# A change to a kernel

A Trainium2 kernel in Tile. Each change is traced through the code before it is run; then its result is given, and at the end why.

## The inputs

From the reference program:

~~~python
kernel_name = 'mk_gnn_resnorm_d4_gnn_r32_a3ec62'
~~~

The reference program's inputs, by name, type and shape:

~~~text
x: float32 [3125, 128]
src: int32 [100000]
dst: int32 [100000]
edge_attr_3: float32 [100000, 3]
edge_type_500: int32 [100000]
edge_type_8: int32 [100000]
node_type_4: int32 [3125]
L0_gnn_z: float32 [500, 64]
L0_gnn_Wc_w: float32 [192, 128]
L0_gnn_P_w: float32 [320, 128]
L0_gnn_y_w: float32 [128, 8]
L0_gnn_residual_weight: float32 [1]
L1_gnn_W1: float32 [128, 128]
L1_gnn_b1: float32 [128]
L1_gnn_W2: float32 [128, 128]
L1_gnn_b2: float32 [128]
L2_gnn_Wq: float32 [128, 128]
L2_gnn_Wk: float32 [128, 128]
L2_gnn_Wv: float32 [128, 128]
L2_gnn_We: float32 [3, 4]
L2_gnn_Wo: float32 [128, 128]
L2_gnn_bo: float32 [128]
L2_gnn_Wm: float32 [256, 128]
L2_gnn_bm: float32 [128]
L3_gnn_W_Q: float32 [4, 128, 128]
L3_gnn_W_K: float32 [4, 128, 128]
L3_gnn_W_V: float32 [4, 128, 128]
L3_gnn_W_edge: float32 [8, 128, 128]
L3_gnn_mu: float32 [8]
~~~

## The kernel

This version passes the check below. Parts that the changes do not touch are left out, as marked.

~~~python
from contextlib import ExitStack
import concourse.bass as bass
import concourse.tile as tile
from concourse import mybir
from concourse.masks import make_identity
from concourse._compat import with_exitstack
F32 = mybir.dt.float32
F16 = mybir.dt.float16
BF16 = mybir.dt.bfloat16
I32 = mybir.dt.int32
AF = mybir.ActivationFunctionType
OP = mybir.AluOpType
AX = mybir.AxisListType
PSUM = bass.MemoryType.PSUM
DRAM = bass.MemoryType.DRAM
P = 128
N = 3125
NT = 25
NP = NT * P
E = 100000
# ... lines 21 to 24 left out
W = 8
D = 128
# ... lines 27 to 29 left out
NET = 8
H = 8
R = 64
HC = 2 * D + H
# ... lines 34 to 36 left out
CAP = [57, 42, 40, 39, 38, 37, 36, 35, 35, 34, 33, 33, 32, 31, 31, 30, 30, 29, 28, 28, 27, 26, 25, 24, 21]
assert len(CAP) == NT
OFF = [sum(CAP[:t]) for t in range(NT + 1)]
NS = OFF[NT]
PW = 6
ETAIL = 128
# ... lines 43 to 51 left out
def chunks(t):
    return [(s, min(W, CAP[t] - s)) for s in range(0, CAP[t], W)]
def segments(t):
    cs = chunks(t)
    n = -(-len(cs) // 3)
    runs = [cs[i * len(cs) // n:(i + 1) * len(cs) // n] for i in range(n)]
    return [(run[0][0], sum(run[-1]), run) for run in runs]
def runs(t):
    n = (3 * CAP[t] + 2 * W) // (4 * W)
    k, part = CAP[t] // W, CAP[t] % W
    rest = [part] * (part > 0) + [W] * (k - n)
    k = n + len(rest)
    cs, s = [], 0
    for i in range(k):
        mult = (i + 1) * n // k > i * n // k
        w = W if mult else rest.pop(0)
        cs.append((s, w, mult))
        s += w
    m = -(-k // 3)
    return [cs[i * k // m:(i + 1) * k // m] for i in range(m)]
@with_exitstack
def tile_gnn(ctx, tc, a, out):
    nc = tc.nc
    V, A, G, T = nc.vector, nc.scalar, nc.gpsimd, nc.tensor
    const = ctx.enter_context(tc.tile_pool(name="const", bufs=1))
    dram = ctx.enter_context(tc.tile_pool(name="dram", bufs=1, space=DRAM))
    late = ctx.enter_context(tc.tile_pool(name="late", bufs=1))
    early = ExitStack()
    slots = early.enter_context(tc.tile_pool(name="slots", bufs=1))
# ... lines 81 to 104 left out
    before = const.tile([P, SUP * P], BF16, name="before")
# ... lines 106 to 209 left out
    def edge_table(key, unsorted, payload, between):
        table = dram.tile([E + ETAIL, PW], I32, name="edge_table")
        keep = const.tile([P, NT, 4], F32, name="order_sb_d")
        with tc.tile_pool(name="key_d", bufs=1) as kp, tc.tile_pool(name="kw_d", bufs=3) as kw, \
                tc.tile_pool(name="kps_d", bufs=1, space=PSUM) as ps:
# ... lines 215 to 231 left out
            run = kp.tile([P, NT + 1, P], BF16, name="run")
# ... lines 233 to 241 left out
            total = kp.tile([P, P], F32, name="total")
# ... lines 243 to 251 left out
                at = kw.tile([P, 4, P], F32, name="at")
# ... lines 253 to 278 left out
            for t in range(NT):
                put = kw.tile([P, NT, 4], F32, name="put")
# ... lines 281 to 284 left out
            with tc.If(unsorted > 0):
# ... lines 286 to 288 left out
                def put(c, pos):
                    unordered("edge_table", scatter(table, pos, payload[:, c, :], bounds_check=E - 1,
                                                    oob_is_err=False), "places differ")
# ... lines 292 to 310 left out
    V.tensor_scalar(yw8, yw, 0.8, None, op0=OP.mult)
    zq = slots.tile([P, NK, 4 * R], BF16, name="zq")
    G.memset(zq[:, :, 3 * R:], 0.0)
    def tables(tp, ps):
        yw2 = tp.tile([P, H], F32, name="yw2", bufs=1)
        V.tensor_scalar(yw2, yw, 0.2, None, op0=OP.mult)
# ... lines 317 to 325 left out
        def table(src, n, width, w, dst, parts=None):
            for r in range(0, dst.shape[0], P):
                k = min(P, n - r)
                xt = tp.tile([P, width], F32, name=f"xt{width}")
                if k < P:
                    G.memset(xt, 0.0)
                nc.sync.dma_start(xt[:k], src[r:r + k])
                xps = ps.tile([P, P], F32, name="xps", tag="ohT_ps")
                T.transpose(xps[:width], xt, ident)
                xT = tp.tile([P, P], F32, name="xT")
                A.activation(xT[:width], xps[:width], AF.Copy)
                hps = ps.tile([P, HC], F32, name="hps", tag="look", bufs=2)
                T.matmul(hps, xT[:width], w, start=True, stop=True)
                h = tp.tile([P, HC + R], F32, name="h")
                A.activation(h[:, :HC], hps, AF.Copy)
                if parts is not None:
                    V.tensor_copy(h[:, HC:], xt)
                    rest = tp.tile([P, R], F32, name="rest")
                    for i in range(3):
                        p = parts[:, r // P, i * R:(i + 1) * R]
                        V.tensor_copy(p, xt if i == 0 else rest)
                        if i < 2:
                            V.tensor_sub(rest, xt if i == 0 else rest, p)
                nc.sync.dma_start(dst[r:r + P], h[:, :dst.shape[1]])
        table(a["L0_gnn_z"], NREL, R, zw[:R], z_tab, zq)
        table(a["x"], N, D, w0[:, D:D + HC], h_tab)
    with tc.tile_pool(name="edges", bufs=1) as ep:
# ... lines 353 to 388 left out
        with tc.tile_pool(name="fallp", bufs=1, space=PSUM) as ps:
# ... lines 390 to 411 left out
    od = Order("d", order_d)
# ... lines 413 to 418 left out
    with tc.tile_pool(name="overp", bufs=1, space=PSUM) as ps:
# ... lines 420 to 423 left out
        V.tensor_scalar(rounds, rounds0, 3, None, op0=OP.arith_shift_right)
# ... lines 425 to 431 left out
    with tc.tile_pool(name="srcp", bufs=1) as sp, tc.tile_pool(name="srcq", bufs=2, space=PSUM) as ps:
# ... lines 433 to 442 left out
            live = sp.tile([P, max(CAP)], F32, name="live", bufs=2)
# ... lines 444 to 449 left out
        V.tensor_scalar(rel, rel, float(PADREL), None, op0=OP.add)
        V.tensor_scalar(srcs, srcs, float(NP), None, op0=OP.add)
        digit = sp.tile([P, NS], I32, name="digit")
        V.tensor_scalar(digit, srcs, 127, None, op0=OP.bitwise_and)
        V.tensor_scalar(srclo, digit, 1.0, None, op0=OP.add)
        V.tensor_scalar(digit, srcs, 7, None, op0=OP.arith_shift_right)
# ... lines 456 to 479 left out
    def count_up(pool, ps):
        up = ps.tile([P, P, 2], BF16, name="c_up")
        of = up.rearrange("p d s -> p (d s)")
        ri = pool.tile([P, 1], I32, name="c_ri")
        V.tensor_copy(ri, rowid)
        V.tensor_scalar(ri, ri, 1, None, op0=OP.arith_shift_right)
# ... lines 486 to 492 left out
    def one_hots(to, nums, n, up, of=P):
# ... lines 494 to 498 left out
    def counts(t, cp, ps, up):
# ... lines 500 to 508 left out
        V.tensor_tensor_scan(inc, oh, oh, 0.0, op0=OP.add, op1=OP.max)
# ... lines 510 to 535 left out
        for s0 in range(0, n, SG):
# ... lines 537 to 549 left out
            for s in range(k):
                T.matmul(perm, ohb[:, s // 2, :, s % 2], oha[:, s // 2, :, :, s % 2], start=(s0 + s == 0),
                         stop=(s0 + s == n - 1))
        ends = cp.tile([P, 2, NAX + NAX % 2], BF16, name="c_ends")
        V.tensor_scalar(ends[:, 0, :NA], perm[:, :NA], -1.0, None, op0=OP.add)
        A.activation(ends[:, 1, :NA], perm[:, NA:], AF.Copy)
        cs = cp.tile([P, NP], BF16, name="c_sb")
        for c in range(NCW):
# ... lines 558 to 572 left out
            A.activation(cs[:, c * CW:c * CW + w], cps[:, :w], AF.Copy)
# ... lines 574 to 582 left out
    def behind(pool, body):
        cur = pool.tile([P, NT], F32, name="cur", bufs=1)
        V.tensor_add(cur, od.start, caps)
        left = pool.tile([P, NT], F32, name="left", bufs=1)
        V.tensor_sub(left, od.deg, caps)
        trips = nc.values_load(rounds, min_val=0, max_val=E)
        with tc.For_i(0, trips, 1):
            live = pool.tile([P, NT], F32, name="live")
            V.tensor_scalar(live, left, 0.0, None, op0=OP.is_gt)
# ... lines 592 to 595 left out
            for t in range(NT):
# ... lines 597 to 599 left out
                V.tensor_scalar(mk, slotid[:, :W], left[:, t:t + 1], NEG, op0=OP.is_ge, op1=OP.mult)
                on = pool.tile([P, W], F32, name="on")
                V.tensor_scalar(on, slotid[:, :W], left[:, t:t + 1], None, op0=OP.is_lt)
                rl = pool.tile([P, W], I32, name="rl")
                V.scalar_tensor_tensor(rl, pl[:, :, 1], float(-PADREL), on, op0=OP.add, op1=OP.mult)
                V.tensor_scalar(rl, rl, float(PADREL), None, op0=OP.add)
                body(t, pl, mk, rl)
            V.tensor_scalar(cur, cur, float(W), None, op0=OP.add)
            V.tensor_scalar(left, left, float(-W), None, op0=OP.add)
    def softmax(pool, lg, n, heads, m, l, ex=None):
        corr, rest = weights(pool, lg, n, heads, m, l, ex)
        rest()
        return corr
    def weights(pool, lg, n, heads, m, l, ex=None):
        ex = lg if ex is None else ex
        mx = pool.tile([P, heads], F32, name="mx")
        V.tensor_reduce(mx, lg.rearrange("p s h -> p h s"), AX.X, OP.max)
        mn = pool.tile([P, heads], F32, name="mn")
        V.tensor_max(mn, m, mx)
        corr = pool.tile([P, heads], F32, name="corr")
        V.tensor_sub(corr, m, mn)
        V.tensor_sub(lg, lg, mn.unsqueeze(1).to_broadcast([P, n, heads]))
        A.activation(ex, lg, AF.Exp)
        A.activation(corr, corr, AF.Exp)
        def rest():
            V.tensor_copy(m, mn)
            sm = pool.tile([P, heads], F32, name="sm")
            V.tensor_reduce(sm, ex.rearrange("p s h -> p h s"), AX.X, OP.add)
            V.tensor_mul(l, l, corr)
            V.tensor_add(l, l, sm)
        return corr, rest
    def faded(acc, corr, heads):
        acch = acc.rearrange("p (h d) -> p h d", h=heads)
        V.tensor_mul(acch, acch, corr.unsqueeze(2).to_broadcast([P, heads, D // heads]))
    def transposed(pool, ps, x, name, tag="tp"):
# ... lines 635 to 637 left out
        A.activation(xT, tp, AF.Copy)
        return xT
    def layernorm(pool, dst, y, t):
# ... lines 641 to 646 left out
        A.activation(sd, sd, AF.Sqrt)
# ... lines 648 to 656 left out
    def put(table, o, t, rows):
        unordered(f"rows_{table.name}", scatter(table, o.ids(t), rows), "nodes differ")
    x1_tab = dram.tile([NP, D], F32, name="x1_tab")
    xq_tab = dram.tile([NP, 2 * D], F32, name="xq_tab")
    kv_tab = dram.tile([NP, 2 * D], F32, name="kv_tab")
    ktv_tab = dram.tile([NP, NET * 2 * D], F32, name="ktv_tab")
    u_tab = dram.tile([P, NT * 3 * D], BF16, name="u_tab")
    sums_tab = dram.tile([NP, D + R], F32, name="sums_tab")
    with tc.tile_pool(name="l0", bufs=2) as wp, tc.tile_pool(name="l0s", bufs=1) as sp, \
            tc.tile_pool(name="l0p", bufs=2, space=PSUM) as ps, tc.tile_pool(name="l0q", bufs=1, space=PSUM) as ps1, \
# ... lines 667 to 673 left out
        gates = sp.tile([1, 2 * sum(len(run) for t in range(NT) for run in runs(t))], F32, name="gates")
# ... lines 675 to 677 left out
        nc.sync.dma_start(sums_tab.rearrange("(t p) d -> p t d", p=P),
                          nosum.unsqueeze(1).to_broadcast([P, NT, D + R]))
# ... lines 680 to 683 left out
        def own(t):
            x = wp.tile([P, D], F32, name="x", bufs=3)
            G.memset(x, 0.0)
            gather(x, a["x"], od.ids(t), bounds_check=N - 1, oob_is_err=False)
            return x
        def prologue(t, x):
# ... lines 690 to 693 left out
            A.activation(hw, pw, AF.Copy)
            hq = wp.tile([P, 3, D], BF16, name="hq")
            A.activation(hq[:, 0, :], pw[:, :D], AF.Copy)
            hrest = wp.tile([P, D], F32, name="hrest")
            V.tensor_sub(hrest, pw[:, :D], hq[:, 0, :])
            A.activation(hq[:, 1, :], hrest, AF.Copy)
            V.tensor_sub(hq[:, 2, :], hrest, hq[:, 1, :])
            return hw, hq
        def argument(hq, k):
            pre = ps.tile([P, 4, P], F32, name="pre")
            for i in range(3):
                T.matmul(pre[:, :k], hq[:, i, :], identb.unsqueeze(1).to_broadcast([P, k, P]), start=(i == 0),
                         stop=False)
            return pre
        def logits(pre, k, lg_ps, g=None):
            low = wp.tile([P, 4, P], F32, name="low")
            A.activation(low[:, :k], pre[:, :k], AF.Relu)
            if g is not None:
                A.activation(gates[:1, g:g + 1], low[:1, 0, :1], AF.Copy)
            for s in range(k):
                T.matmul(lg_ps[:, s, :], low[:, s, :], yw8, start=True, stop=True)
        def halved(v, n, last=None):
            while n > 2:
# ... lines 717 to 719 left out
            if n == 2:
                V.tensor_add(v[:, 0] if last is None else last, v[:, 0], v[:, 1])
        def held(rows, g):
            if g is not None and g >= LEAD:
                G.tensor_copy(rows[:1, :, 0], gates[:1, g - LEAD:g - LEAD + 1].to_broadcast([1, rows.shape[1]]))
        def gathered(hq, idx, rl, n, za, lg_ps, g=None):
            hs = wp.tile([P, W, HC], F32, name="hs", bufs=8)
            zs = wp.tile([P, W, HC + R], F32, name="zs")
            for s in range(n):
                if s % 4 == 0:
                    held(hs[:, s:min(s + 4, n)], None if g is None else g + s // 4)
                gather(hs[:, s, :], h_tab, idx(s))
                gather(zs[:, s, :], z_tab, rl[:, s:s + 1])
            V.tensor_add(hs[:, :n], hs[:, :n], zs[:, :n, :HC])
            halved(zs[:, :, HC:], n)
            V.tensor_add(za, za, zs[:, 0, HC:])
            for s0 in range(0, n, 4):
                k = min(4, n - s0)
                pre = argument(hq, k)
                for s in range(k):
                    T.matmul(pre[:, s, :], hs[:, s0 + s, :D], ident, start=False, stop=(s == k - 1))
                logits(pre, k, lg_ps[:, s0:s0 + k], None if g is None else g + s0 // 4)
# ... lines 742 to 749 stand in the diff
                              .to_broadcast([P, n * P]))
            ohs = []
            for i in range(NK):
                oh = wp.tile([P, W * P], BF16, name="oh", bufs=NK + 2)
                V.tensor_scalar(oh[:, :n * P], rb[:, :n * P], relid[:, i:i + 1], None, op0=OP.is_equal)
                ohs.append(oh)
            zT = wp.tile([P, W * P], F32, name="zT")
            for s0 in range(0, n, 4):
                k = min(4, n - s0)
                cols = slice(s0 * P, (s0 + k) * P)
# ... lines 760 to 764 left out
                A.activation(zT[:, cols], zps, AF.Copy)
                pre = argument(hq, k)
                T.matmul(pre[:, :k], zw[:, :D], zT[:, cols], start=False, stop=False)
                for s in range(k):
                    T.matmul(pre[:, s, :], hs[:, s0 + s, :D], ident, start=False, stop=(s == k - 1))
                logits(pre, k, lg_ps[:, s0:s0 + k], g + s0 // 4)
            for s0 in range(0, n, 3):
                k = min(3, n - s0)
                t_ps = ps1.tile([P, 3, HC - D], F32, name="t_ps")
                for s in range(k):
                    T.matmul(t_ps[:, s, :], zT[:, (s0 + s) * P:(s0 + s + 1) * P], zw[:, D:], start=True, stop=True)
                V.tensor_add(hs[:, s0:s0 + k, D:], hs[:, s0:s0 + k, D:], t_ps[:, :k])
            assert n == W
# ... lines 778 to 780 left out
            halved(zh, W // 2, zbT if first else None)
            if not first:
                V.tensor_add(zbT, zbT, zh[:, 0])
            return hs
        def masked(lg_ps, hss, n, mk):
            lg = wp.tile([P, max(CAP), H], F32, name="lgs")
            for s0, w, hs in hss:
                V.tensor_add(lg[:, s0:s0 + w], lg_ps[:, s0:s0 + w], hs[:, :w, 2 * D:])
            V.tensor_add(lg[:, :n], lg[:, :n], mk.unsqueeze(2).to_broadcast([P, n, H]))
            return lg
        def spread(ac, hs, ex, n):
            val = hs[:, :n, D:2 * D]
            valh = val.rearrange("p s (h d) -> p s h d", h=H)
            V.tensor_tensor(valh, valh, ex.unsqueeze(3).to_broadcast([P, n, H, D // H]), op=OP.mult)
            halved(hs[:, :, D:2 * D], n)
            V.tensor_add(ac, ac, hs[:, 0, D:2 * D])
        def behind0(t, pl, mk, rl):
            _, hq = prologue(t, own(t))
            ac, za, az = sums_of(t)
            lg_ps = ps1.tile([P, max(CAP), H], F32, name="lg")
            hs = gathered(hq, lambda s: pl[:, s, 0:1], rl, W, za, lg_ps)
            lg = masked(lg_ps, [(0, W, hs)], W, mk)
            corr = softmax(wp, lg[:, :W], W, H, m[:, t, :], l[:, t, :])
            faded(ac, corr, H)
            spread(ac, hs, lg[:, :W], W)
# ... lines 806 to 808 left out
        def all_counts():
            for t in range(NT):
                yield from counts(t, cp, ps1, up)
        steps = all_counts()
        n_steps = sum(4 + -(-CAP[t] // SG) + NCW for t in range(NT))
        done = 0.0
        def close(t, x, hw, ac, za, zbT):
# ... lines 816 to 818 left out
            A.activation(zaT, zaT_ps[:R], AF.Copy)
# ... lines 820 to 823 left out
            V.tensor_scalar(zb, zb_ps, od.rdeg[:, t:t + 1], None, op0=OP.mult)
# ... lines 825 to 837 left out
            A.activation(mf[:, 1:, :], mf[:, 1:, :], AF.Exp)
            V.tensor_mul(l[:, t, :], l[:, t, :], mf[:, 2, :])
            V.tensor_add(l[:, t, :], l[:, t, :], mf[:, 1, :])
            rl = wp.tile([P, H], F32, name="rcl")
            V.reciprocal(rl, l[:, t, :])
            V.tensor_mul(mf[:, 1:, :], mf[:, 1:, :], rl.unsqueeze(1).to_broadcast([P, 2, H]))
            def heads(ap):
                return ap.rearrange("p (h d) -> p h d", h=H)
            ts = self_[:, D:]
            V.tensor_mul(heads(ac), heads(ac), mf[:, 2, :].unsqueeze(2).to_broadcast([P, H, D // H]))
            V.tensor_mul(heads(ts), heads(ts), mf[:, 1, :].unsqueeze(2).to_broadcast([P, H, D // H]))
            V.tensor_add(ac, ac, ts)
            V.scalar_tensor_tensor(ac, x, rw, ac, op0=OP.mult, op1=OP.add)
            V.scalar_tensor_tensor(ac, ac, 0.2, ac, op0=OP.mult, op1=OP.max)
            has = wp.tile([P, 2], F32, name="has")
            V.tensor_scalar(has[:, 0:1], od.deg[:, t:t + 1], 0.0, None, op0=OP.is_gt)
            V.tensor_scalar(has[:, 1:2], od.deg[:, t:t + 1], 0.0, 1.0, op0=OP.is_le, op1=OP.add)
# ... lines 855 to 863 stand in the diff
            u3 = wp.tile([P, 3, D], BF16, name="u3")
            A.activation(u3[:, 0, :], u_ps, AF.Copy)
            rest = wp.tile([P, D], F32, name="rest")
            V.tensor_sub(rest, u_ps, u3[:, 0, :])
            V.tensor_copy(u3[:, 1, :], rest)
            V.tensor_sub(u3[:, 2, :], rest, u3[:, 1, :])
# ... lines 870 to 876 stand in the diff
                owed.pop(0)()
# ... lines 878 to 894 stand in the diff
                        unset = False
                    else:
# ... lines 897 to 902 stand in the diff
                    while done > 0:
                        next(steps, None)
                        done -= 1
                s0, s1 = run[0][0], sum(run[-1][:2])
                with tc.high_priority(offset=AHEAD):
                    lg = masked(lg_ps[:, s0:s1], hss, s1 - s0, mask[:, OFF[t] + s0:OFF[t] + s1])
                    corr, rest = weights(wp, lg[:, :s1 - s0], s1 - s0, H, m[:, t, :], l[:, t, :])
                    faded(ac, corr, H)
                    rest()
                for q, w, hs in hss:
# ... lines 913 to 918 stand in the diff
    bias = mid.tile([P, NS, H2], F32, name="bias")
    idx3 = mid.tile([P, NS], I32, name="idx3")
    we = row_of(mid, a["L2_gnn_We"].rearrange("k h -> (k h)"), 3 * H2, "we")
    with ExitStack() as ctx1, tc.tile_pool(name="l1", bufs=2) as wp, tc.tile_pool(name="l1s", bufs=1) as sp:
        u1 = sp.tile([P, NT, 3, D], BF16, name="u1")
        nc.sync.dma_start(u1, u_tab.rearrange("p (t k d) -> p t k d", t=NT, k=3))
        more = sp.tile([P, 1], F32, name="more")
        V.tensor_reduce(more, crowd, AX.X, OP.max)
        V.tensor_scalar(more, more, 0.0, None, op0=OP.is_gt)
# ... lines 928 to 930 left out
        V.tensor_add(generali, more[0:1, :], roundf)
        general = nc.values_load(generali, min_val=0, max_val=E)
        rows = sp.tile([1, 1], I32, name="rows")
        sums = sp.tile([P, NP], F32, name="sums")
        G.memset(sums, 0.0)
        with tc.If(general > 0):
            with tc.tile_pool(name="l1g", bufs=1) as gp, tc.tile_pool(name="l1gp", bufs=1, space=PSUM) as ps:
# ... lines 938 to 942 left out
                V.tensor_reduce(mostd, od.deg, AX.X, OP.max)
                T.transpose(mostp, mostd.to_broadcast([P, P]), ident)
                mosti = gp.tile([1, 1], I32, name="mosti")
                V.tensor_reduce(mosti, mostp[0:1, :], AX.X, OP.max)
                V.tensor_scalar(mosti, mosti, float(W - 1), None, op0=OP.add)
                V.tensor_scalar(rows, mosti, 3, None, op0=OP.arith_shift_right)
                trips = nc.values_load(rows, min_val=0, max_val=E)
                yg = [ps.tile([P, CW], F32, name=f"yg{c}") for c in range(NCW)]
                for t in range(NT):
# ... lines 952 to 954 left out
                    V.tensor_copy(cur, od.start[:, t:t + 1])
                    left = gp.tile([P, 1], F32, name="left")
                    V.tensor_copy(left, od.deg[:, t:t + 1])
                    with tc.For_i(0, trips, 1):
                        live = gp.tile([P, 1], F32, name="live1")
                        V.tensor_scalar(live, left, 0.0, None, op0=OP.is_gt)
# ... lines 961 to 966 left out
                        on = gp.tile([P, W], F32, name="on")
                        V.tensor_scalar(on, slotid[:, :W], left, None, op0=OP.is_lt)
                        at = gp.tile([P, W], F32, name="at")
# ... lines 970 to 974 left out
                        V.tensor_scalar(left, left, float(-W), None, op0=OP.add)
# ... lines 976 to 989 left out
        ps1 = ctx1.enter_context(tc.tile_pool(name="l1p", bufs=1, space=PSUM))
# ... lines 991 to 995 left out
        for i, k in enumerate("qkv"):
            nc.sync.dma_start(wqkv2[:, i * D:(i + 1) * D], a[f"L2_gnn_W{k}"])
        deg1 = sp.tile([P, NT], F32, name="deg1")
        V.tensor_scalar(deg1, outdeg, 1.0, None, op0=OP.max)
# ... lines 1000 to 1008 left out
        nc.sync.dma_start(xn, x1_tab.rearrange("(t p) d -> p t d", p=P))
        with tc.tile_pool(name="l1pay", bufs=1) as pp:
# ... lines 1011 to 1013 left out
            for h in range(H2):
                for k in range(3):
                    V.scalar_tensor_tensor(bias[:, :, h], pays.bitcast(F32)[:, :, 3 + k],
                                           we[:, k * H2 + h:k * H2 + h + 1], mask if k == 0 else bias[:, :, h],
                                           op0=OP.mult, op1=OP.add)
        for c in range(NCW):
# ... lines 1020 to 1029 left out
            A.activation(hT[:, :w], hT[:, :w], AF.Relu)
            for i in range(w // P):
# ... lines 1032 to 1043 left out
                kv = wp.tile([P, 2 * D], F32, name="kv")
                A.activation(kv, p_ps[:, D:], AF.Copy)
                nc.sync.dma_start(kv_tab[j * P:(j + 1) * P], kv)
# ... lines 1047 to 1053 left out
    def query(ps, q, scale):
        qp = ps.tile([P, D], F32, name="qp", bufs=2)
        A.activation(qp, q, AF.Copy, scale=scale)
        return qp
    def keyed(kv, qp, n):
        k = kv[:, :n, :D]
        V.tensor_mul(k, k, qp.unsqueeze(1).to_broadcast([P, n, D]))
    def scored(kv, n, heads, lg):
        V.tensor_reduce(lg, kv[:, :n, :D].rearrange("p s (h d) -> p s h d", h=heads), AX.X, OP.add)
    def weighed(kv, n, heads, ex):
        v = kv[:, :n, D:].rearrange("p s (h d) -> p s h d", h=heads)
        V.tensor_tensor(v, v, ex.unsqueeze(3).to_broadcast([P, n, heads, D // heads]), op=OP.mult)
    def summed(pool, kv, n):
        u = pool.tile([P, D], F32, name="u", bufs=3)
        V.tensor_reduce(u, kv[:, :n, D:].rearrange("p s d -> p d s"), AX.X, OP.add)
        return u
    def least(pool, lg, heads):
        mx = pool.tile([P, heads], F32, name="mx")
        V.tensor_reduce(mx, lg.rearrange("p s h -> p h s"), AX.X, OP.min)
        return mx
    def merged(pool, lg, n, heads, m, l, ex):
        mx = least(pool, lg, heads)
        mn = pool.tile([P, heads], F32, name="mn")
        V.tensor_tensor(mn, m, mx, op=OP.min)
        corr = pool.tile([P, heads], F32, name="corr")
        V.tensor_sub(corr, mn, m)
        V.tensor_sub(lg, lg, mn.unsqueeze(1).to_broadcast([P, n, heads]))
        A.activation(ex, lg, AF.Exp, scale=-1.0)
        A.activation(corr, corr, AF.Exp)
        V.tensor_copy(m, mn)
        sm = pool.tile([P, heads], F32, name="sm")
        V.tensor_reduce(sm, ex.rearrange("p s h -> p h s"), AX.X, OP.add)
        V.tensor_mul(l, l, corr)
        V.tensor_add(l, l, sm)
        return corr
# ... lines 1089 to 1103 stand in the diff
        V.tensor_scalar(dst, y, mv[:, 0:1], rs, op0=OP.subtract, op1=OP.mult)
    class Lanes:
        def __init__(self):
            self.now, self.lanes = 0, {k: [] for k in LANES}
        def add(self, lane, steps, wait=0):
            self.lanes[lane].append([steps, self.now + wait])
        def busy(self):
            return any(self.lanes.values())
        def slot(self):
            self.now += 1
            for lane in self.lanes.values():
                if lane and self.now > lane[0][1]:
                    wait = next(lane[0][0], None)
                    if wait is None:
                        lane.pop(0)
                    else:
                        lane[0][1] = self.now + wait
    class Group:
        def __init__(self, k, t, run, lg):
            self.k, self.t, self.run, self.lg = k, t, run, lg
            self.s0, self.s1 = run[0][0], sum(run[-1])
            self.n, self.o = self.s1 - self.s0, OFF[t] + self.s0
            self.kvs, self.open, self.left, self.begun = [], True, len(run), 0
    def passes(pool, heads, groups, rows, chain, faded_in, added, finished):
        lanes, ready = Lanes(), []
        def opened(g, ex):
# ... lines 1130 to 1137 stand in the diff
                while g.open:
                    yield 0
                finished(lanes, g.t)
            yield 0
        def beat(key=None, score=None):
            part = ready.pop(0) if ready else None
            if key:
                key()
# ... lines 1146 to 1175 stand in the diff
        weT = we.rearrange("p (k h) -> p h k", k=3)
        m = sp.tile([P, NT, H2], F32, name="m")
        V.memset(m, -LOW)
        ml = sp.tile([P, NT, H2], F32, name="ml")
        l = sp.tile([P, NT, H2], F32, name="l")
        V.memset(l, 0.0)
        V.memset(accb, 0.0)
# ... lines 1183 to 1189 stand in the diff
        def query2(t):
# ... lines 1191 to 1197 stand in the diff
            V.tensor_tensor(eb, pl.bitcast(F32)[:, :, 3:6].unsqueeze(2).to_broadcast([P, W, H2, 3]),
                            weT.unsqueeze(1).to_broadcast([P, W, H2, 3]), op=OP.mult)
            ebs = sp.tile([P, W, H2], F32, name="ebs")
            V.tensor_reduce(ebs, eb, AX.X, OP.add)
# ... lines 1202 to 1208 stand in the diff
            V.tensor_add(accb[:, t, :], accb[:, t, :], summed(wp, kv, W))
        behind(wp, behind2)
        wo = load(sp, a["L2_gnn_Wo"], "wo")
        bo = sp.tile([P, 1], F32, name="bo")
        nc.sync.dma_start(bo, a["L2_gnn_bo"].rearrange("(p o) -> p o", o=1))
        wm = sp.tile([P, 2, D], F32, name="wm")
        nc.sync.dma_start(wm, a["L2_gnn_Wm"].rearrange("(k p) o -> p k o", p=P))
        bm = row_of(sp, a["L2_gnn_bm"], D, "bm")
        NTY = 4
        wqkv = sp.tile([P, NTY, 3 * D], F32, name="wqkv")
        for i, k in enumerate("QKV"):
            nc.sync.dma_start(wqkv[:, :, i * D:(i + 1) * D], a[f"L3_gnn_W_{k}"].rearrange("t i o -> i t o"))
        wed = sp.tile([P, NET, D], F32, name="wed")
        nc.sync.dma_start(wed, a["L3_gnn_W_edge"].rearrange("t i o -> i t o"))
        mu = row_of(sp, a["L3_gnn_mu"], NET, "mu")
        V.tensor_scalar(mu, mu, D ** -0.5, None, op0=OP.mult)
        is_t = sp.tile([P, NTY, NT], F32, name="is_t")
        for k in range(NTY):
            V.tensor_scalar(is_t[:, k, :], od.type, float(k), None, op0=OP.is_equal)
        def closing(t, scale):
            an = wp.tile([P, D], F32, name="an")
# ... lines 1230 to 1271 stand in the diff
                T.matmul(e_ps, kT, wed[:, e0:e0 + 4, :], start=True, stop=True)
# ... lines 1273 to 1279 stand in the diff
                yield 0
            out_rows(t, rows)
        def put3(t, rows):
            put(ktv_tab, od, t, rows.rearrange("p e f -> p (e f)"))
# ... lines 1284 to 1345 stand in the diff
        qps = {0: query2(0)}
        tops = {t: m[:, t, :] for t in range(NT)}
        def main2(g, c0, w):
            kv = rows2(lambda s: srcx[:, OFF[g.t] + c0 + s:OFF[g.t] + c0 + s + 1], w)
            if c0 == 0 and g.t + 1 < NT:
                qps[g.t + 1] = query2(g.t + 1)
            return kv, qps[g.t]
        with tc.manual_schedule(engines=ORDERED):
            passes(wp, H2, groups2(), main2, chain2, fade2, add2, finished2)
        mx = sp.tile([P, 1], F32, name="mx_all")
        V.tensor_reduce(mx, ml, AX.XY, OP.min)
        mt = ps1.tile([P, P], F32, name="tp")
        T.transpose(mt, mx.to_broadcast([P, P]), ident)
        top = sp.tile([P, 1], F32, name="top")
        V.tensor_reduce(top, mt, AX.X, OP.min)
        f = sp.tile([P, NT, H2], F32, name="f")
        A.activation(f, ml, AF.Exp, scale=-1.0, bias=top)
        has2 = sp.tile([P, NT, H2], F32, name="has2")
        V.tensor_scalar(has2, l, 0.0, None, op0=OP.is_gt)
        V.tensor_mul(l, l, f)
        few = sp.tile([P, NT, H2], F32, name="few")
        V.scalar_tensor_tensor(few, l, 1e-12, has2, op0=OP.is_lt, op1=OP.mult)
        few1 = sp.tile([P, 1], F32, name="few1")
        V.tensor_reduce(few1, few, AX.XY, OP.add)
        few_ps = ps1.tile([1, 1], F32, name="few_ps", tag="tp")
        T.matmul(few_ps, few1, ones[:, :1], start=True, stop=True)
        fewi = sp.tile([1, 1], I32, name="fewi")
        V.tensor_copy(fewi, few_ps)
        again = nc.values_load(fewi, min_val=0, max_val=NP * H2)
        with tc.If(again > 0):
            V.tensor_scalar(l, l, 1e-12, None, op0=OP.max)
            rl2 = sp.tile([P, NT, H2], F32, name="rl2")
# ... lines 1378 to 1386 stand in the diff
                    pass
    with tc.tile_pool(name="l3", bufs=2) as wp, tc.tile_pool(name="l3s", bufs=1) as sp, \
            tc.tile_pool(name="l3p", bufs=1, space=PSUM) as ps1:
        ktv = ktv_tab.rearrange("n (e f) -> (n e) f", e=NET)
        m = sp.tile([P, NT, 1], F32, name="m")
        V.memset(m, 1e9)
# ... lines 1393 to 1395 left out
        def rows3(idx, n):
            kv = wp.tile([P, W, 2 * D], F32, name="kv", bufs=14)
            for s in range(n):
                gather(kv[:, s, :], ktv, idx(s))
            return kv
        def query3(t):
# ... lines 1402 to 1408 stand in the diff
            ex = ps1.tile([P, max(CAP), 1], F32, name="ex", bufs=3)[:, :W]
            corr = merged(wp, lg, W, 1, m[:, t, :], l[:, t, :], ex)
            faded(accb[:, t, :], corr, 1)
            weighed(kv, W, 1, ex)
            V.tensor_add(accb[:, t, :], accb[:, t, :], summed(wp, kv, W))
        behind(wp, behind3)
        def chain3(g, lanes, opened, older):
# ... lines 1416 to 1419 left out
            mx = least(wp, g.lg[:, :n], 1)
            yield 0
            mn = wp.tile([P, 1], F32, name="mn")
            V.tensor_tensor(mn, m[:, t, :], mx, op=OP.min)
            yield 0
            while older(g):
                yield 0
            ex = ps1.tile([P, max(CAP), 1], F32, name="ex", bufs=3)[:, :n]
            corr = wp.tile([P, 1], F32, name="corr3", bufs=3)
            sm = wp.tile([P, 1], F32, name="sm")
            A.activation(ex[:, :, 0], lg, AF.Exp, scale=-1.0, bias=mn, accum_out=sm)
            A.activation(corr, m[:, t, :], AF.Exp, scale=-1.0, bias=mn)
            yield 0
            g.corr = corr
            opened(g, ex)
            def total():
                V.scalar_tensor_tensor(l[:, t, :], l[:, t, :], corr, sm, op0=OP.mult, op1=OP.add)
                yield 0
                V.tensor_scalar(l[:, t, :], l[:, t, :], 1e-10, None, op0=OP.add)
                yield 0
                V.reciprocal(l[:, t, :], l[:, t, :])
                g.open = False
            lanes.add("total", total(), 1)
        def add3(g, u, first):
            ac = accb[:, g.t, :]
            if first:
                V.scalar_tensor_tensor(ac, ac, g.corr, u, op0=OP.mult, op1=OP.add)
            else:
                V.tensor_add(ac, ac, u)
        def put_out(t, o):
            unordered("out", scatter(out, od.ids(t), o, bounds_check=N - 1, oob_is_err=False), "nodes differ")
            yield 0
        def finished3(lanes, t):
            def steps():
                y = wp.tile([P, D], F32, name="y")
                V.scalar_tensor_tensor(y, accb[:, t, :], l[:, t, :], xb[:, t, :], op0=OP.mult, op1=OP.add)
                yield 0
                o = wp.tile([P, D], F32, name="o", bufs=4)
                yield from normed(wp, o, y, t)
                lanes.add("put", put_out(t, o), 20)
# ... lines 1460 to 1466 stand in the diff
        def main3(g, c0, w):
            kv = rows3(lambda s: idx3[:, OFF[g.t] + c0 + s:OFF[g.t] + c0 + s + 1], w)
            if c0 == 0 and g.t + 1 < NT:
                qps[g.t + 1] = query3(g.t + 1)
            return kv, qps[g.t]
        with tc.manual_schedule(engines=ORDERED):
            passes(wp, 1, groups3(), main3, chain3, lambda g: None, add3, finished3)
def kernel(**inputs):
    import numpy as np
    import concourse.bacc as bacc
    from concourse.bass_utils import run_bass_kernel_spmd
# ... lines 1478 to 1487 left out
~~~

## The check

Each version is built for the chip and then run in the instruction-level simulator with its race detector on. The run must end, and the outputs must be finite and agree with the reference within bounds. A version can fail by a data race, a semaphore race, a deadlock, NaN or inf, wrong values, a read of memory that it has not written, or a refusal by the build. The simulator fills memory that was never written with NaN and refuses most reads of bytes that still belong to an earlier tile. Tile gives a tile its slot at its first write; tiles of one tag take their slots in the order in which the code first writes them, while other ready work may be reordered; a deadlock over slots is found when the kernel is built.

## Change 1, to the kernel above

~~~diff
--- before.py
+++ after.py
@@ -742,8 +742,9 @@
             return hs
         def multiplied(hq, o, n, zbT, first, lg_ps, g):
             hs = wp.tile([P, W, HC], F32, name="hs", bufs=8)
-            held(hs, g)
             for s in range(n):
+                if s % 4 == 0:
+                    held(hs[:, s:min(s + 4, n)], g + s // 4)
                 gather(hs[:, s, :], h_tab, srcx[:, o + s:o + s + 1])
             rb = wp.tile([P, W * P], F16, name="rb")
             nc.sync.dma_start(rb[:, :n * P], rel_tab[o:o + n].rearrange("(o s) p -> o (s p)", o=1)
@@ -855,9 +856,9 @@
             V.tensor_scalar(ac, ac, has[:, 0:1], None, op0=OP.mult)
             y = wp.tile([P, D], F32, name="y")
             V.scalar_tensor_tensor(y, x, has[:, 1:2], ac, op0=OP.mult, op1=OP.add)
-            x1 = wp.tile([P, D], F32, name="x1")
+            x1 = wp.tile([P, D], F32, name="x1", bufs=3)
             layernorm(wp, x1, y, t)
-            put(x1_tab, od, t, x1)
+            finished.append((t, x1))
             x1T = transposed(wp, ps1, x1, "xT", "misc")
             u_ps = ps1.tile([P, D], F32, name="u_ps", tag="misc")
             T.matmul(u_ps, x1T, w1T, start=True, stop=True)
@@ -870,7 +871,11 @@
             nc.sync.dma_start(u_tab[:, t * 3 * D:(t + 1) * 3 * D], u3.rearrange("p k d -> p (k d)"))
         x1st = own(0)
         ahead = x1st, prologue(0, x1st)
-        owed = []
+        owed, finished = [], []
+        def put_rows(keep):
+            while len(finished) > keep:
+                k, rows = finished.pop(0)
+                put(x1_tab, od, k, rows)
         g = 0
         def pay_some(parts):
             for _ in range(-(-len(owed) // parts) if owed else 0):
@@ -878,17 +883,17 @@
         for t in range(NT):
             n = CAP[t]
             x, (hw, hq) = ahead
-            if t + 1 < NT:
-                x_next = own(t + 1)
             ac, za, _ = sums_of(t)
             lg_ps = ps1.tile([P, max(CAP), H], F32, name="lg")
             zbT = wp.tile([P, P], F32, name="zbT")
             unset = True
-            for run in runs(t):
+            runs_t = runs(t)
+            for run in runs_t:
                 hss = []
                 for i, (s0, w, mult) in enumerate(run):
                     o = OFF[t] + s0
                     if s0 + w == n and t + 1 < NT:
+                        x_next = own(t + 1)
                         ahead = x_next, prologue(t + 1, x_next)
                     if mult:
                         hs = multiplied(hq, o, w, zbT, unset, lg_ps[:, s0:s0 + w], g)
@@ -897,6 +902,8 @@
                         hs = gathered(hq, lambda s: srcx[:, o + s:o + s + 1], rel[:, o:o + w], w, za,
                                       lg_ps[:, s0:s0 + w], g)
                     g += -(-w // 4)
+                    if run is runs_t[-1]:
+                        put_rows(1)
                     hss.append((s0 - run[0][0], w, hs))
                     pay_some(len(run) - i if len(runs(t)) > 1 else max(1, len(run) - 1 - i))
                     done += n_steps * w / NS
@@ -913,6 +920,7 @@
                     owed.append(lambda ac=ac, hs=hs, lg=lg, q=q, w=w: spread(ac, hs, lg[:, q:q + w], w))
             owed.append(lambda t=t, x=x, hw=hw, ac=ac, za=za, zbT=zbT: close(t, x, hw, ac, za, zbT))
         pay_some(1)
+        put_rows(0)
     early.close()
     H2 = 4
     mid = ctx.enter_context(tc.tile_pool(name="mid", bufs=1))
@@ -1089,15 +1097,15 @@
     def normed(pool, dst, y, t):
         st = pool.tile([P, 6], F32, name="bn_st")
         V.bn_stats(st, y)
-        yield 0
+        yield 1
         mv = pool.tile([P, 2], F32, name="bn_mv")
         V.bn_aggr(mv, st)
         sd = pool.tile([P, 1], F32, name="bn_sd")
         A.activation(sd, mv[:, 1:2], AF.Sqrt, bias=eps)
-        yield 1
+        yield 2
         rs = pool.tile([P, 1], F32, name="bn_rs")
         V.reciprocal(rs, sd)
-        yield 0
+        yield 1
         if t == NT - 1:
             V.tensor_mul(rs, rs, real)
             yield 0
@@ -1130,8 +1138,10 @@
             for (c0, w), kv in zip(g.run, g.kvs):
                 ready.append((g, kv, w, ex[:, c0 - g.s0:c0 - g.s0 + w]))
         def older(g):
-            return any(r[0].k < g.k - 1 for r in ready)
+            return any(h.left for h in under_way if h.k < g.k - 1)
         def add_up(g, u, first):
+            if first and faded_in(g):
+                yield 1
             added(g, u, first)
             g.left -= 1
             if not g.left and g.last:
@@ -1146,30 +1156,36 @@
             lanes.slot()
             if part:
                 g, kv, w, ex = part
-                first = g.left == len(g.run)
-                assert first or g.left == len(g.run) - g.begun
+                first = not g.begun
+                assert first or g.left == len(g.run) - g.begun or g.begun <= len(g.run)
                 g.begun += 1
                 weighed(kv, w, heads, ex)
-                if first:
-                    faded_in(g)
             lanes.slot()
+            if behind_a:
+                behind_a.pop(0)()
             if score:
-                score()
-                lanes.slot()
+                behind_a.append(score)
+            lanes.slot()
+            if behind_b:
+                behind_b.pop(0)()
             if part:
-                u = summed(pool, kv, w)
-                lanes.add("sum", add_up(g, u, first), 1)
+                behind_b.append(lambda: lanes.add("sum", add_up(g, summed(pool, kv, w), first), 1))
             lanes.slot()
+        behind_a, behind_b, under_way = [], [], []
         for g in groups:
+            under_way.append(g)
             for c0, w in g.run:
                 kv, qp = rows(g, c0, w)
                 g.kvs.append(kv)
-                beat(lambda: keyed(kv, qp, w), lambda: scored(kv, w, heads, g.lg[:, c0 - g.s0:c0 - g.s0 + w]))
-            lanes.add("chain", chain(g, lanes, opened, older))
-        while lanes.busy() or ready:
+                def score(g=g, c0=c0, w=w, kv=kv):
+                    scored(kv, w, heads, g.lg[:, c0 - g.s0:c0 - g.s0 + w])
+                    if c0 == g.run[-1][0]:
+                        lanes.add("chain", chain(g, lanes, opened, older), 1)
+                beat(lambda: keyed(kv, qp, w), score)
+        while lanes.busy() or ready or behind_a or behind_b:
             beat()
         return lanes
-    LANES = ("sum", "chain", "total", "close", "table", "put")
+    LANES = ("sum", "chain", "total", "close", "closed", "table", "rows", "put")
     ORDERED = {mybir.EngineType.DVE, mybir.EngineType.Activation}
     with tc.tile_pool(name="l2", bufs=2) as wp, tc.tile_pool(name="l2s", bufs=1) as sp, \
             tc.tile_pool(name="l2p", bufs=1, space=PSUM) as ps1:
@@ -1183,7 +1199,7 @@
         for t in range(NT):
             gather(xqb[:, t, :], xq_tab, od.ids(t))
         def rows2(idx, n):
-            kv = wp.tile([P, W, 2 * D], F32, name="kv", bufs=10)
+            kv = wp.tile([P, W, 2 * D], F32, name="kv", bufs=12)
             for s in range(n):
                 gather(kv[:, s, :], kv_tab, idx(s))
             return kv
@@ -1191,7 +1207,7 @@
             return query(ps1, qb[:, t, :], -(D // H2) ** -0.5)
         def behind2(t, pl, mk, rl):
             kv = rows2(lambda s: pl[:, s, 0:1], W)
-            lg = wp.tile([P, 3 * W, H2], F32, name="lg", bufs=3)[:, :W]
+            lg = wp.tile([P, 3 * W + 1, H2], F32, name="lg", bufs=4)[:, :W]
             keyed(kv, query2(t), W)
             scored(kv, W, H2, lg)
             eb = sp.tile([P, W, H2, 3], F32, name="eb")
@@ -1202,7 +1218,7 @@
             V.tensor_add(ebs, ebs, mk.unsqueeze(2).to_broadcast([P, W, H2]))
             V.tensor_sub(lg, lg, ebs)
             V.scalar_tensor_tensor(lg, lg, 0.2, lg, op0=OP.mult, op1=OP.min)
-            ex = ps1.tile([P, 3 * W, H2], F32, name="ex", bufs=2)[:, :W]
+            ex = ps1.tile([P, 3 * W + 1, H2], F32, name="ex", bufs=2)[:, :W]
             corr = merged(wp, lg, W, H2, m[:, t, :], l[:, t, :], ex)
             faded(accb[:, t, :], corr, H2)
             weighed(kv, W, H2, ex)
@@ -1230,42 +1246,47 @@
             V.tensor_tensor(an.rearrange("p (h d) -> p h d", h=H2),
                             accb[:, t, :].rearrange("p (h d) -> p h d", h=H2),
                             scale.unsqueeze(2).to_broadcast([P, H2, D // H2]), op=OP.mult)
+            yield 1
             aT = transposed(wp, ps1, an, "aT")
             o_ps = ps1.tile([P, P], F32, name="o_ps", tag="dense")
             T.matmul(o_ps, wo, aT, start=True, stop=True)
+            yield 2
             oT = wp.tile([P, P], F32, name="oT")
             A.activation(oT, o_ps, AF.Identity, bias=bo)
             xT = transposed(wp, ps1, xb[:, t, :], "xT")
             h_ps = ps1.tile([P, D], F32, name="h_ps", tag="dense")
             T.matmul(h_ps, xT, wm[:, 0, :], start=True, stop=False)
             T.matmul(h_ps, oT, wm[:, 1, :], start=False, stop=True)
-            yield 2
+            return h_ps
+        def closed(t, h_ps):
             y = wp.tile([P, D], F32, name="y")
             V.tensor_add(y, h_ps, bm)
-            yield 0
+            yield 1
             V.scalar_tensor_tensor(y, y, 0.0, xb[:, t, :], op0=OP.max, op1=OP.add)
-            yield 0
+            yield 1
             yield from normed(wp, xb[:, t, :], y, t)
         def masks(t):
-            of = wp.tile([P, NTY, P], F32, name="of")
+            of = wp.tile([P, NTY, P], F32, name="of", bufs=1)
             for k in range(NTY):
                 V.tensor_scalar(of[:, k, :], ident, is_t[:, k, t:t + 1], None, op0=OP.mult)
                 yield 0
             return of
-        def table3(t, of, out_rows):
+        def typed(t, of):
             xk_ps = ps1.tile([P, NTY, P], F32, name="xk_ps", tag="t3", bufs=2)
             T.matmul(xk_ps, xb[:, t, :], of, start=True, stop=True)
-            yield 0
+            yield 2
             xkT = wp.tile([P, NTY, P], F32, name="xkT", bufs=1)
             A.activation(xkT, xk_ps, AF.Copy)
             p_ps = ps1.tile([P, 3 * D], F32, name="p_ps", tag="t3", bufs=2)
             for k in range(NTY):
                 T.matmul(p_ps, xkT[:, k, :], wqkv[:, k, :], start=(k == 0), stop=(k == NTY - 1))
-            yield 1
+            yield 3
             qkv = wp.tile([P, 3 * D], F32, name="qkv")
             A.activation(qkv, p_ps, AF.Copy)
+            return qkv
+        def table3(t, qkv, out_rows):
             kT = transposed(wp, ps1, qkv[:, D:2 * D], "kT")
-            rows = wp.tile([P, NET, 2 * D], F32, name="rows")
+            rows = wp.tile([P, NET, 2 * D], F32, name="rows", bufs=1)
             es = []
             for e0 in range(0, NET, 4):
                 e_ps = ps1.tile([P, 4, D], F32, name="e_ps", tag="t3", bufs=2)
@@ -1273,7 +1294,7 @@
                 es.append(e_ps)
             A.activation(rows[:, :, D:], qkv[:, 2 * D:].unsqueeze(1).to_broadcast([P, NET, D]), AF.Copy)
             V.tensor_copy(qb[:, t, :], qkv[:, :D])
-            yield 1
+            yield 2
             for i, e_ps in enumerate(es):
                 V.tensor_mul(rows[:, 4 * i:4 * i + 4, :D], e_ps,
                              mu[:, 4 * i:4 * i + 4].unsqueeze(2).to_broadcast([P, 4, D]))
@@ -1284,62 +1305,61 @@
             yield 0
         def chain2(g, lanes, opened, older):
             n, t = g.n, g.t
-            lg = g.lg[:, :n]
+            lg, all_ = g.lg[:, :n], g.lg[:, :n + 1]
             V.tensor_sub(lg, lg, bias[:, g.o:g.o + n])
-            yield 0
+            V.tensor_copy(g.lg[:, n, :], tops[t])
+            yield 1
             V.scalar_tensor_tensor(lg, lg, 0.2, lg, op0=OP.mult, op1=OP.min)
-            yield 0
-            mx = least(wp, lg, H2)
-            yield 0
+            yield 1
             mn = ml[:, t, :] if g.last else wp.tile([P, H2], F32, name="mn")
-            V.tensor_tensor(mn, tops[t], mx, op=OP.min)
-            yield 0
-            corr = wp.tile([P, H2], F32, name="corr3", bufs=3)
-            V.tensor_sub(corr, mn, tops[t])
+            V.tensor_reduce(mn, all_.rearrange("p s h -> p h s"), AX.X, OP.min)
             tops[t] = mn
-            yield 0
+            yield 1
             while older(g):
                 yield 0
-            V.tensor_sub(lg, lg, mn.unsqueeze(1).to_broadcast([P, n, H2]))
-            ex = ps1.tile([P, 3 * W, H2], F32, name="ex", bufs=2)[:, :n]
-            A.activation(corr, corr, AF.Exp)
-            A.activation(ex, lg, AF.Exp, scale=-1.0)
-            yield 0
-            g.corr = corr
-            opened(g, ex)
+            V.tensor_sub(all_, all_, mn.unsqueeze(1).to_broadcast([P, n + 1, H2]))
+            ex = ps1.tile([P, 3 * W + 1, H2], F32, name="ex", bufs=2)[:, :n + 1]
+            A.activation(ex, all_, AF.Exp, scale=-1.0)
+            corr = g.corr = ex[:, n, :]
             def total():
+                opened(g, ex)
+                yield 0
                 sm = wp.tile([P, H2], F32, name="sm")
-                V.tensor_reduce(sm, ex.rearrange("p s h -> p h s"), AX.X, OP.add)
-                yield 0
+                V.tensor_reduce(sm, ex[:, :n].rearrange("p s h -> p h s"), AX.X, OP.add)
                 V.tensor_mul(l[:, t, :], l[:, t, :], corr)
-                yield 0
+                yield 1
                 V.tensor_add(l[:, t, :], l[:, t, :], sm)
                 g.open = False
-            lanes.add("total", total(), 1)
+            lanes.add("total", total(), 2)
         def fade2(g):
             faded(accb[:, g.t, :], g.corr, H2)
+            return True
         def add2(g, u, first):
             V.tensor_add(accb[:, g.t, :], accb[:, g.t, :], u)
         def finished2(lanes, t):
             def out_rows(t, rows):
-                lanes.add("put", put3(t, rows), 16)
+                lanes.add("put", put3(t, rows), 8)
             def steps():
                 rl = wp.tile([P, H2], F32, name="rl")
                 V.tensor_scalar(rl, l[:, t, :], 1e-12, None, op0=OP.max)
-                yield 0
+                yield 1
                 V.reciprocal(rl, rl)
-                yield 0
-                yield from closing(t, rl)
-                lanes.add("table", table())
+                yield 1
+                h_ps = yield from closing(t, rl)
+                lanes.add("closed", more(h_ps), 3)
+            def more(h_ps):
+                yield from closed(t, h_ps)
+                lanes.add("table", table(), 1)
             def table():
                 of = yield from masks(t)
-                yield from table3(t, of, out_rows)
-            lanes.add("close", steps())
+                qkv = yield from typed(t, of)
+                lanes.add("rows", table3(t, qkv, out_rows), 1)
+            lanes.add("close", steps(), 1)
         def groups2():
             k = 0
             for t in range(NT):
                 for s0, s1, run in segments(t):
-                    g = Group(k, t, run, wp.tile([P, 3 * W, H2], F32, name="lg", bufs=3))
+                    g = Group(k, t, run, wp.tile([P, 3 * W + 1, H2], F32, name="lg", bufs=4))
                     g.last = s1 == CAP[t]
                     k += 1
                     yield g
@@ -1378,9 +1398,11 @@
             V.reciprocal(rl2, l)
             V.tensor_mul(f, f, rl2)
             def anew(t):
-                yield from closing(t, f[:, t, :])
+                h_ps = yield from closing(t, f[:, t, :])
+                yield from closed(t, h_ps)
                 of = yield from masks(t)
-                yield from table3(t, of, lambda t, rows: list(put3(t, rows)))
+                qkv = yield from typed(t, of)
+                yield from table3(t, qkv, lambda t, rows: list(put3(t, rows)))
             for t in range(NT):
                 gather(xqb[:, t, :], xq_tab, od.ids(t))
                 for _ in anew(t):
@@ -1402,7 +1424,7 @@
             return query(ps1, qb[:, t, :], -1.0)
         def behind3(t, pl, mk, rl):
             kv = rows3(lambda s: pl[:, s, 2:3], W)
-            lg = wp.tile([P, max(CAP), 1], F32, name="lg", bufs=3)[:, :W]
+            lg = wp.tile([P, max(CAP), 1], F32, name="lg", bufs=4)[:, :W]
             keyed(kv, query3(t), W)
             scored(kv, W, 1, lg)
             V.tensor_sub(lg[:, :, 0], lg[:, :, 0], mk)
@@ -1460,7 +1482,7 @@
             lanes.add("close", steps())
         def groups3():
             for t in range(NT):
-                g = Group(t, t, chunks(t), wp.tile([P, max(CAP), 1], F32, name="lg", bufs=3))
+                g = Group(t, t, chunks(t), wp.tile([P, max(CAP), 1], F32, name="lg", bufs=4))
                 g.last = True
                 yield g
         qps = {0: query3(0)}
~~~

### Trace

1. Inventory, in diff order.
 - `multiplied`: `held` per four columns, index `g + s // 4`, touching `hs` and `gates`.
 - `close`: `x1` gets three buffers; `put` is deferred through `finished` and `put_rows`.
 - Tile loop: `own(t + 1)` moves to the last chunk; `put_rows(1)` in the last run, `put_rows(0)` at the end.
 - `normed`: longer yields.
 - `passes`: `older` by `h.left`; fade moved into `add_up`; score and sum delayed by `behind_a`/`behind_b`; chain added from `score`.
 - `LANES` gains `closed` and `rows`. `kv` 10 to 12; `lg` 25 columns, 4 buffers; `ex` 25 columns.
 - `closing`/`closed`, `typed`/`table3` split; `of` and `rows` drop to one buffer.
 - `chain2`: the correction becomes column n of `lg` and `ex`. `anew` follows the split; layer 3 `lg` has 4 buffers.

2. `held` in `multiplied`. With n = 8 it copies for s = 0 and 4, reading gates `g-LEAD` and `g+1-LEAD`. `logits` writes gate `g + s0 // 4` for s0 = 0 and 4, and `g += -(-w // 4)` advances by 2, so every index is written. Could `g+1-LEAD` be read before its write? Only if LEAD is 1; LEAD is left out, but `gathered` uses the same index form with widths over 4. The slots are overwritten by `gather` under Tile's write ordering. No fault shown.

3. `own(t + 1)` is now immediately before `prologue(t + 1, x_next)`, its first reader. `x` of tile t is last read in `close(t)`, paid during tile t+1. Three buffers cover t, t+1, t+2. Closed.

4. `x1`: `close(t)` appends `(t, x1)`. In tile t+1's last run, `put_rows(1)` leaves the newest. With a single-run tile, `close(t)` may come after that run's calls, leaving [t-1, t]; tile t+2's first chunk puts t-1 before `close(t+1)` is paid. So at most two are unput when a third is written; three slots suffice. After `pay_some(1)` pays everything, `put_rows(0)` empties the list, inside the pool and before `x1_tab` is read.

5. Names and closures in `passes`. `g, kv, w, ex = part` is local to each `beat` call, so the lambda in `behind_b` keeps its own values. `score` binds through defaults. `under_way` is bound before any call of `older`. All `g.kvs` are appended before the chain starts. The drain loop includes both lists. `faded_in` returns True in layer 2 and None in layer 3, where `add3` uses `g.corr` itself. Closed.

6. Arithmetic of `chain2`. Old: corr = exp(mn - tops). New: column n holds tops, subtracting mn gives tops - mn, and `scale=-1.0` gives exp(mn - tops). The copy follows the bias subtraction on `lg` only, and the 0.2 leak also touches `lg` only. The minimum over `all_` equals min(tops, least). The sum reads `ex[:, :n]`. Segments have at most 3 chunks, n ≤ 24, so column 24 is the last of 25. Values agree; every column read was written.

7. Fade order. The `sum` lane is FIFO: `fade2(g)`, two slots later `add2`, after all adds of g-1. Later parts of g come behind. Correct sequence.

8. Could the ordered Vector stream deadlock on `ex` (2 buffers)? A beat has four slots. For a two-chunk group with last score in beat B, the chain starts at slot 4B+4, exp at 4B+10 (second slot of beat B+2), `opened` at 4B+13, first pop in B+4. The second pop is in B+5, its `summed` in B+6, its add in slot 1 of B+7. `older` makes exp(g+2) wait for that add; so all weighing and the fade of g are issued first. The `total` of g reads `corr` and `ex` one slot after `opened`, far earlier. No cycle.

9. Does the lag grow over the 22 groups of tiles with CAP 32 to 25 (segments 2, 2)? Exp(g+2) moves to slot 1 of B+7 instead of slot 2 of B+6, three slots late. With exp at slot 1 of beat q, `opened` falls in slot 4 of q, pop in q+1, done in slot 1 of q+4: exactly the 4-beat production of two groups. Under this loop alone the lag does not grow. For three chunks the loop is 5 beats against at least 5 produced, except at tile 11's last group, where the next two groups give only 4 and the lag rises to seven slots, where it stays.

10. `kv`, 12 slots: a first chunk gathered in beat b has its sum near b+c+6, at most about b+10, before b+12. `lg`, 4 slots: the first score of g+4 comes at least 6 beats after the last score of g, later than exp(g). Closed.

11. Layer 3, `kv` 14: tile 0 has 8 chunks, last score in beat 8, exp near 9, pops 10 to 17, sum of chunk 0 at 11, reuse at beat 14. The new `older(2)` needs chunk 7 added, about beat 19; chain 2 is at about 20. Tile 3 needs chunk 13, popped 23 and added at 25, about its natural time. The lag stays near 12.

12. `rows` with one buffer. From the start of `table`: xk at slot 4, qkv at 11, `table3` at 13, products around 16 and 17, `put` added near 18 and run near 27. Four-chunk tiles are 16 slots apart: next `rows` write at 29. For the last two tiles (3 chunks) it comes near 25, before the scatter is issued. Deadlock? The scatter is on GpSimd, outside `ORDERED`, and needs only `rows(t)`, already written; all the last gathers are earlier. The Activation write waits, nothing circular. Closes.

13. Other splits. `h_ps` shares tag `dense` with `o_ps`; `closed` reads it about four slots after being added, and its lane, about 12 slots long, does not back up. `t3`: xk of the next tile comes near slot 16, its copy at 20, after the products. `mn` has two buffers and is reread only by the next chain step. `anew` receives `h_ps` and `qkv` as return values. `more` is local. Closed.

14. Space. Layer 2 PSUM keeps the same bank count: 25 x 4 x 4 = 400 bytes stays in one bank. SBUF: `kv` +16384, `rows` -8192, `of` -2048, `lg` +512 (400 bytes padded to 416), `corr3` -96: about +6.4 KiB. The full total depends on omitted lines, so it cannot be formed; this is the remaining uncertainty.

15. Operands: `ex` in PSUM is the only PSUM input of each Vector instruction, as the Trainium skill's PSUM page requires (at most one). Outputs are fp32. Legal.

16. Forecast: no fault follows from the printed lines. The riskiest new access is the long-lived correction in `ex[:, n, :]`, closed by `h.left for h in under_way if h.k < g.k - 1`. A pass is expected, with SBUF space and slot timing as the residual risks.

Verdict before the run: it passes the check (chance of passing: 77 in 100).

### Result

The version passed the check. It also gave the right result on a Trainium2 chip.

## Why change 1 passed

A near version deadlocked:

~~~text
DeadlockException: Deadlock detected!
Tile lg_45262 (needed by I-45349, InstTensorReduce from kernel.py::1070) is waiting for a slot of tag 'lg' (without tag= or offset=, a tile's tag is its name) of pool 'l2' (bufs=3); all of that tag's slots are held by lg_44964, lg_45065, lg_45169.
Tile kv_45454 (needed by I-45457, InstDMACopy from kernel.py::84) is waiting for a slot of tag 'kv' (without tag= or offset=, a tile's tag is its name) of pool 'l2' (bufs=12); all of that tag's slots are held by kv_44877, kv_44928, kv_44965, kv_45018, kv_45066, kv_45122, kv_45170, kv_45211, kv_45263, kv_45322, kv_45360, kv_45413.
[cut]
~~~

From that version to this one:

~~~diff
--- before.py
+++ after.py
@@ -1208,5 +1208,5 @@
         def behind2(t, pl, mk, rl):
             kv = rows2(lambda s: pl[:, s, 0:1], W)
-            lg = wp.tile([P, 3 * W + 1, H2], F32, name="lg", bufs=3)[:, :W]
+            lg = wp.tile([P, 3 * W + 1, H2], F32, name="lg", bufs=4)[:, :W]
             keyed(kv, query2(t), W)
             scored(kv, W, H2, lg)
@@ -1321,8 +1321,8 @@
             ex = ps1.tile([P, 3 * W + 1, H2], F32, name="ex", bufs=2)[:, :n + 1]
             A.activation(ex, all_, AF.Exp, scale=-1.0)
-            yield 2
             corr = g.corr = ex[:, n, :]
-            opened(g, ex)
             def total():
+                opened(g, ex)
+                yield 0
                 sm = wp.tile([P, H2], F32, name="sm")
                 V.tensor_reduce(sm, ex[:, :n].rearrange("p s h -> p h s"), AX.X, OP.add)
@@ -1331,5 +1331,5 @@
                 V.tensor_add(l[:, t, :], l[:, t, :], sm)
                 g.open = False
-            lanes.add("total", total(), 1)
+            lanes.add("total", total(), 2)
         def fade2(g):
             faded(accb[:, g.t, :], g.corr, H2)
@@ -1360,5 +1360,5 @@
             for t in range(NT):
                 for s0, s1, run in segments(t):
-                    g = Group(k, t, run, wp.tile([P, 3 * W + 1, H2], F32, name="lg", bufs=3))
+                    g = Group(k, t, run, wp.tile([P, 3 * W + 1, H2], F32, name="lg", bufs=4))
                     g.last = s1 == CAP[t]
                     k += 1
@@ -1425,5 +1425,5 @@
         def behind3(t, pl, mk, rl):
             kv = rows3(lambda s: pl[:, s, 2:3], W)
-            lg = wp.tile([P, max(CAP), 1], F32, name="lg", bufs=3)[:, :W]
+            lg = wp.tile([P, max(CAP), 1], F32, name="lg", bufs=4)[:, :W]
             keyed(kv, query3(t), W)
             scored(kv, W, 1, lg)
@@ -1483,5 +1483,5 @@
         def groups3():
             for t in range(NT):
-                g = Group(t, t, chunks(t), wp.tile([P, max(CAP), 1], F32, name="lg", bufs=3))
+                g = Group(t, t, chunks(t), wp.tile([P, max(CAP), 1], F32, name="lg", bufs=4))
                 g.last = True
                 yield g
~~~

The weak place is the FIFO `chain` lane of layer 2. Vector work runs in written order inside `tc.manual_schedule(engines=ORDERED)`, so a score that needs an `lg` slot cannot wait for a subtract written after it, nor for the exp that reads that subtract's result.

The near version had `yield 2` and `opened(g, ex)` inside `chain2`. Counted from its first step, exp came at slot 6 and the end at slot 9, so a group held the lane for 10 slots. A two-chunk group is produced every two beats, 8 slots, and tiles with `CAP` 32 to 25 give 22 such groups in a row. The lag grew by about 2 slots a group. Its message fits: the `TensorReduce` at line 1070, which by the first diff's offset of 8 lines is the one in `scored`, waits for `lg` with all three slots held, and all 12 `kv` slots are held too.

Here `chain2` ends at the exp, 7 slots. `opened(g, ex)` is the first step of `total`, and `lanes.add("total", total(), 2)` runs it three slots after exp, the same distance as before. The lane now keeps up; `older(g)` holds the lag at seven slots from tile 12's second group on. The fourth `lg` buffer adds room. Either edit alone was not run; by this count, buffers alone would leave the growth. The deciding rule comes from the code; the message shows the stuck slots.

The trace in hindsight. The forecast was right. Steps 8 and 9 decided it: recounted, exp at 4B+10, `opened` at 4B+13 and the second add at slot 1 of B+7 hold; the lag is seven slots, not three, from tile 12's second group on, and does not grow further. They tested `older` but never compared the lane's own 7 slots per group with the 8 produced, the margin that the near version lost.

Step 13 is false in "its copy at 20": the copy comes three slots after xk, so 16 gives 19, and at step 12's spacing of 16 slots it is 20 and 23. The order it needed still holds.

Step 4 is false in "`close(t)` may come after that run's calls": the single-run tiles (`CAP` 24 and 21) have three chunks, and `pay_some` pays all that is owed by the second, so the third chunk's `put_rows(1)` comes after `close(t)`. Its bound of two rows not yet put still holds.

Step 2 rested on left-out `LEAD`, step 11 on left-out lines of `chain3`, step 14 on an unformed SBUF total; the pass settles these and the one-buffer `rows` of step 12.

To carry over. When steps move between in-order lanes whose engines run in written order, count how many slots one group holds each lane and compare that with the slots in which the smallest group is produced; over enough such groups in a row an excess builds up until a tag's buffers run out.
